# A change to a kernel

A Trainium2 kernel in raw Bass. Each change is traced through the code before it is run; then its result is given, and at the end why.

## The inputs

From the reference program:

~~~python
kernel_name = 'mk_xattn_ffn_d2_seqx_r4_03ad41'
~~~

The reference program's inputs, by name, type and shape:

~~~text
x: float32 [4, 512, 512]
ctx_512: float32 [4, 512, 128]
L0_xattn_Wq: float32 [128, 128]
L0_xattn_Wk: float32 [128, 128]
L0_xattn_gamma_raw: float32 []
L0_ffn_gate_w: float32 [8, 512]
L0_ffn_w1: float32 [8, 352, 512]
L0_ffn_w2: float32 [8, 512, 352]
L0_ffn_w3: float32 [8, 352, 512]
L0_ffn_sw1: float32 [704, 512]
L0_ffn_sw2: float32 [512, 704]
L0_ffn_sw3: float32 [704, 512]
L1_xattn_Wq: float32 [2048, 512]
L1_xattn_w_kc_q: float32 [16, 128, 384]
L1_xattn_w_kc_kv: float32 [16, 128, 128]
L1_xattn_W_qr: float32 [16, 384, 64]
L1_xattn_W_kr: float32 [16, 128, 64]
L1_xattn_Wo: float32 [512, 2048]
L1_ffn_w_gate: float32 [2048, 512]
L1_ffn_w_up: float32 [2048, 512]
L1_ffn_w_down: float32 [512, 2048]
~~~

## The kernel

This version passes the check below. Parts that the changes do not touch are left out, as marked.

~~~python
import concourse.bass as bass
from concourse import mybir
from contextlib import ExitStack
FP32 = mybir.dt.float32
FP16 = mybir.dt.float16
U32 = mybir.dt.uint32
ALU = mybir.AluOpType
ACT = mybir.ActivationFunctionType
AX = mybir.AxisListType
P = 128
B, S, D = 4, 512, 512
KD = D // P
NT = S // P
C = 128
TOPK = int(S * 0.3)
EPS = 1e-5
E = 8
# ... lines 18 to 24 left out
SC = 64.0
PSC = 1024.0
# ... lines 27 to 32 left out
def ds(start, size):
    return bass.ds(start, size)
def start_at_one(eng, *sems):
    for s in sems:
        eng.nop().then_inc(s, 1)
def after(eng, sem, n):
    eng.wait_ge(sem, n + 1)
class Scope:
    def __init__(self, nc, ctx):
        self.nc, self.ctx = nc, ctx
    def sb(self, name, shape, dt=FP32):
        return self.ctx.enter_context(self.nc.sbuf_tensor(name, shape, dt))
    def ps(self, name, shape=(P, 512), dt=FP32):
        return self.ctx.enter_context(self.nc.psum_tensor(name, list(shape), dt))
    def sem(self, name):
        return self.ctx.enter_context(self.nc.semaphore(name))
class LayerNorm:
    def __init__(self, sc, keep, tag, xn, psT, mv=None, rstd=None):
        self.k, self.xn, self.psT = keep, xn, psT
# ... lines 52 to 59 left out
        self.s_lo = sc.sem(f"{tag}_lo_ready")
# ... lines 61 to 67 left out
    def root(self, nc, a, b, done):
        a.wait_ge(self.s_var, done + 1)
        nc.scalar.activation(self.std[:, :], self.mv[:, :, 1], ACT.Sqrt,
                             bias=self.k.eps[:, 0:1]).then_inc(self.s_std, 1)
# ... lines 72 to 78 left out
    def vector(self, nc, v, b, done):
        self.stats(nc, v, b)
        self.inverse(nc, v, b, done)
        for n in range(NT + 1):
            if n < NT:
                if n >= 2:
                    v.wait_ge(self.s_xt, 4 * done + n - 1)
                nc.vector.tensor_scalar(self.xn[n % 2][:, :], self.k.x[:, 4 * b + n, :], self.mv[:, n, 0:1],
                                        self.rstd[:, n:n + 1], ALU.subtract, ALU.mult).then_inc(self.s_xn, 1)
            if n >= 1:
                m = n - 1
                v.wait_ge(self.s_hi, 4 * done + m + 1)
                nc.vector.tensor_tensor(self.k.xT[:, b, :, 1, m * P:(m + 1) * P],
                                        self.psT[m % 2][:, :].rearrange("p (k t) -> p k t", k=KD),
                                        self.k.xT[:, b, :, 0, m * P:(m + 1) * P],
                                        ALU.subtract).then_inc(self.s_lo, 1)
    def rows(self, nc, v, b, waits=True):
        self.inverse(nc, v, b, b)
        for n in range(NT):
            if waits and b > 0:
                v.wait_ge(self.s_xt, 4 * b - 3 + n)
            nc.vector.tensor_scalar(self.xn[n][:, :], self.k.x[:, 4 * b + n, :], self.mv[:, n, 0:1],
                                    self.rstd[:, n:n + 1], ALU.subtract, ALU.mult).then_inc(self.s_xn, 1)
    def highs(self, nc, a, b):
        for n in range(NT):
            a.wait_ge(self.s_xt, 4 * b + n + 1)
            nc.scalar.activation(self.k.xT[:, b, :, 0, n * P:(n + 1) * P],
                                 self.psT[n][:, :].rearrange("p (k t) -> p k t", k=KD),
                                 ACT.Copy).then_inc(self.s_hi, 1)
    def lows(self, nc, v, b):
        for n in range(NT):
            v.wait_ge(self.s_hi, 4 * b + n + 1)
            nc.vector.tensor_tensor(self.k.xT[:, b, :, 1, n * P:(n + 1) * P],
                                    self.psT[n][:, :].rearrange("p (k t) -> p k t", k=KD),
                                    self.k.xT[:, b, :, 0, n * P:(n + 1) * P],
                                    ALU.subtract).then_inc(self.s_lo, 1)
    def transposes(self, nc, pe, b, waits=True):
        for n in range(NT):
            pe.wait_ge(self.s_xn, 4 * b + n + 1)
            if waits and b > 0:
                pe.wait_ge(self.s_lo, 4 * b - 3 + n)
# ... lines 120 to 123 left out
    def scalar(self, nc, a, b, done):
        self.root(nc, a, b, done)
        for n in range(NT):
            a.wait_ge(self.s_xt, 4 * done + n + 1)
            nc.scalar.activation(self.k.xT[:, b, :, 0, n * P:(n + 1) * P],
                                 self.psT[n % 2][:, :].rearrange("p (k t) -> p k t", k=KD),
                                 ACT.Copy).then_inc(self.s_hi, 1)
    def tensor(self, nc, pe, done):
        for n in range(NT):
            pe.wait_ge(self.s_xn, 4 * done + n + 1)
            if n >= 2:
                after(pe, self.s_lo, 4 * done + n - 1)
            for k in range(KD):
                last = nc.tensor.transpose(self.psT[n % 2][:, k * P:(k + 1) * P],
                                           self.xn[n % 2][:, k * P:(k + 1) * P], self.k.ident[:, :])
            last.then_inc(self.s_xt, 1)
def split_matmuls(nc, out, pairs):
    n = len(pairs)
    for i, (lhs, rhs) in enumerate(pairs):
        nc.tensor.matmul(out, lhs(0), rhs(0), start=i == 0, stop=False)
        nc.tensor.matmul(out, lhs(0), rhs(1), start=False, stop=False)
        last = nc.tensor.matmul(out, lhs(1), rhs(0), start=False, stop=i == n - 1)
    return last
class Keep:
# ... lines 148 to 155 left out
    def normed(self, sc, tag):
        self.xT = sc.sb(f"xT_{tag}", [P, B, KD, 2, S], FP16)
    def attention(self, sc):
        self.wvo = sc.sb("wvo", [P, H, 2, D], FP16)
        self.wqc = sc.sb("wqc", [P, H // 2, KD, 2, 2 * R], FP16)
        self.wkr = sc.sb("wkr", [P, H, 2, 2 * R], FP16)
        self.kvs = sc.sb("kvs", [P, 2 * B, 2, S], FP16)
class Scratch:
    def __init__(self, nc):
        t = lambda name, shape, dt: nc.dram_tensor(name, shape, dt).ap()
        self.wqc = t("wqc_scratch", (H // 2, P, KD * 2 * 2 * R), FP16)
        self.wvo = t("wvo_scratch", (H, P, 2 * D), FP16)
        self.wkr = t("wkr_scratch", (H, P, 4 * R), FP16)
# ... lines 169 to 175 stand in the diff
        wq, wk = sc.sb("wq0", [P, P]), sc.sb("wk0", [P, P])
        gam = sc.sb("gam", [P, 8])
        GR, GS, OMG, HG = (gam[:, i:i + 1] for i in range(4))
        gate_raw = sc.sb("gate_raw", [P, KD, E])
        gate32 = sc.sb("gate32", [P, KD, E])
# ... lines 181 to 185 left out
        xn = [rest[:, i, :] for i in range(NT)]
# ... lines 187 to 212 left out
        st_q = [sc.sb(f"st_q{i}", [P, KD, 2, 2, R], FP16) for i in range(2)]
# ... lines 214 to 217 left out
        c_q, c_vo, c_kr = sc.sb("c_q", [P, KD, R]), sc.sb("c_vo", [P, D]), sc.sb("c_kr", [P, R])
# ... lines 219 to 222 left out
        ps_proj = sc.ps("ps_proj")
        ps_sim = [sc.ps(f"ps_sim{i}") for i in range(2)]
        ps_T = [sc.ps(f"ps_T{i}") for i in range(2)]
        ps_wc = sc.ps("ps_wc")
        ps_wq = sc.ps("ps_wq")
        ps_vo = sc.ps("ps_vo")
        ps_bad = ps_wc
        ln = LayerNorm(sc, keep, "ln1", xn, ps_T + ps_sim, mv1, rstd1)
# ... lines 231 to 235 left out
        s_qps, s_qk = sc.sem("proj_in_psum"), sc.sem("proj_in_sbuf")
        s_sps, s_sim = sc.sem("sim_in_psum"), sc.sem("sim_in_sbuf")
        s_sgm, s_mask, s_at = sc.sem("sigmoid_done"), sc.sem("masked"), sc.sem("A_transposed")
        s_blend, s_blend_t = sc.sem("blended"), sc.sem("blended_tile")
        s_var0, s_std0 = sc.sem("var0_ready"), sc.sem("std0_ready")
        s_raw = [sc.sem(f"prep_raw{i}") for i in range(2)]
        s_wcps, s_wc = sc.sem("wc_in_psum"), sc.sem("wc_in_sbuf")
        s_pps, s_p32 = sc.sem("prep_in_psum"), sc.sem("prep_in_sbuf")
        s_phi, s_plo = sc.sem("prep_hi"), sc.sem("prep_lo")
        s_rope_in, s_rope, s_rhi, s_rlo = sc.sem("rope_in"), sc.sem("rope_done"), sc.sem("rope_hi"), sc.sem("rope_lo")
        s_tab = sc.sem("rope_tables")
        s_gate = sc.sem("gate_split")
        s_wst = [sc.sem(f"weights_stored{i}") for i in range(2)]
# ... lines 249 to 259 stand in the diff
            sp.dma_start(GR, d["gamma"]).then_inc(s_gam, 16)
            for b in range(B):
                sp.dma_start(keep.x[:, 4 * b:4 * b + 4, :],
                             d["x"][b * S:(b + 1) * S, :].rearrange("(t p) n -> p t n", p=P)).then_inc(s_x, 16)
            sp.dma_start(gate_raw[:, :, :], d["gate_wT"].rearrange("(k p) e -> p k e", p=P)).then_inc(s_gw, 16)
            sp.wait_ge(s_zero, 1)
            def load_head(h, par):
                rows = ds(h * P, P)
# ... lines 268 to 273 left out
            def batch(b, more):
                for hh in range(4):
                    pp = hh // 2
                    if more or hh < 2:
                        after(sp, s_phi, 12 * b + 3 * hh + 3)
                        load_head(4 * b + hh + 2, hh % 2)
                    if hh % 2:
                        pair = 2 * b + pp
                        after(sp, s_plo, 2 * pair + 2)
                        sp.dma_start(scratch.wqc[pair, :, :], st_q[pp][:, :, :, :, :].rearrange("p k l h r -> p (k l h r)")).then_inc(s_wst[pp], 16)
                        sp.dma_start(scratch.wvo[ds(2 * pair, 2), :, :].rearrange("h p n -> p h n"),
                                     st_v[pp][:, :, :, :].rearrange("p h l n -> p h (l n)")).then_inc(s_wst[pp], 16)
                        sp.dma_start(scratch.wkr[ds(2 * pair, 2), :, :].rearrange("h p n -> p h n"),
                                     st_k[pp][:, :, :, :, :].rearrange("p h l a r -> p h (l a r)")).then_inc(s_wst[pp], 16)
                for u in range(2):
                    rows = scratch.xs[ds((2 * b + u) * (TILES // E * P), TILES // E * P), :]
                    sp.dma_start(rows.rearrange("(t p) n -> p t n", p=P),
                                 zeros[:, :].unsqueeze(1).to_broadcast([P, TILES // E, D])).then_inc(s_zst, 16)
                for u in range(2):
                    sp.wait_ge(s_rlo, 2 * b + u + 1)
                    sp.dma_start(scratch.kvs[2 * b + u, :, :],
                                 st_c[u][:, :, :].rearrange("p l n -> p (l n)")).then_inc(s_cst[u], 16)
            for par in range(2):
                load_head(par, par)
            with sp.Fori(0, B - 1) as b:
                batch(b, True)
            batch(B - 1, False)
            for pp in range(2):
                sp.wait_ge(s_wst[pp], 48 * B + 1)
                sp.wait_ge(s_cst[pp], 16 * B + 1)
            sp.wait_ge(s_zst, 16 * E)
        @block.gpsimd
        def _(pool):
# ... lines 307 to 322 left out
            nc.gpsimd.tensor_tensor(gate_w[:, :, 1, :], gate32[:, :, :], gate_w[:, :, 0, :],
                                    ALU.subtract).then_inc(s_gate, 1)
            with pool.Fori(0, 2) as i:
# ... lines 326 to 328 left out
                for par in range(2):
                    for hh in range(4):
# ... lines 331 to 338 left out
                        last.then_inc(s_plo, 1)
                    for u in range(2):
# ... lines 341 to 353 left out
                        nc.gpsimd.tensor_tensor(st_c[u][:, 1, :], rope[:, :], st_c[u][:, 0, :],
                                                ALU.subtract).then_inc(s_rlo, 1)
                        pool.drain()
        @block.scalar
        def _(a):
# ... lines 359 to 361 left out
            def similarities(b):
                for w, T in enumerate((QT, KT)):
                    a.wait_ge(s_qps, 2 * b + w + 1)
                    nc.scalar.activation(T[:, :], ps_proj[:, :], ACT.Copy).then_inc(s_qk, 1)
                for n in range(NT):
                    a.wait_ge(s_sps, 4 * b + n + 1)
                    nc.scalar.activation(sim[:, b % 2, n, :], ps_sim[n % 2][:, :], ACT.Copy,
                                         scale=1.0 / (float(C // 4) ** 0.5 * 4)).then_inc(s_sim, 1)
            def deviations(b):
# ... lines 371 to 373 left out
                nc.scalar.activation(std0[:, :], mv0[:, :, 1], ACT.Sqrt, bias=keep.eps[:, 0:1]).then_inc(s_std0, 1)
            def batch(b, more):
                after(a, s_blend, b)
                nc.scalar.activation(A[:, :, :], sim[:, b % 2, :, :], ACT.Sigmoid).then_inc(s_sgm, 1)
                for hh in range(4):
# ... lines 379 to 381 left out
                    nc.scalar.activation(wc[:, :], ps_wc[:, 0:R], ACT.Copy).then_inc(s_wc, 1)
                    a.wait_ge(s_pps, n + 1)
                    after(a, s_plo, n)
                    nc.scalar.activation(c_q[:, :, :], ps_wq[:, 0:KD * R].rearrange("p (k r) -> p k r", k=KD),
                                         ACT.Copy, scale=SC)
                    nc.scalar.activation(c_vo[:, :], ps_vo[:, :], ACT.Copy, scale=SC).then_inc(s_p32, 1)
                    nc.scalar.activation(c_kr[:, :], r_kr[q][:, :], ACT.Copy, scale=SC)
                    a.drain()
                    pp, e = hh // 2, hh % 2
                    after(a, s_wst[pp], 48 * b)
                    nc.scalar.activation(st_q[pp][:, :, 0, e, :], c_q[:, :, :], ACT.Copy).then_inc(s_phi, 1)
                    nc.scalar.activation(st_v[pp][:, e, 0, :], c_vo[:, :], ACT.Copy).then_inc(s_phi, 1)
                    nc.scalar.activation(st_k[pp][:, e, 0, :, :], c_kr[:, :].unsqueeze(1).to_broadcast([P, 2, R]),
                                         ACT.Copy).then_inc(s_phi, 1)
                if more:
                    similarities(b + 1)
                ln.root(nc, a, b, b)
# ... lines 399 to 404 stand in the diff
                    after(a, s_cst[u], 16 * b)
                    nc.scalar.activation(st_c[u][:, 0, :], rope[:, :], ACT.Copy).then_inc(s_rhi, 1)
            similarities(0)
            deviations(0)
            with a.Fori(0, B - 1) as b:
# ... lines 410 to 424 left out
        def search(v, b, par):
# ... lines 426 to 431 left out
            for k in range(PROBES):
# ... lines 433 to 444 left out
                if k == 0:
                    nc.vector.tensor_scalar(off[:, :], cur[:, 1, :], TARGET, 1.0 / DENSITY, ALU.subtract, ALU.mult)
# ... lines 447 to 512 left out
        def _(v):
# ... lines 514 to 518 left out
            def batch(b, more):
# ... lines 520 to 546 left out
                v.nop().then_inc(s_blend, 1)
                ln.stats(nc, v, b)
                if more:
                    row_stats(v, b + 1, (b + 1) % 2)
                ln.rows(nc, v, b, waits=False)
                ln.lows(nc, v, b)
            with v.Fori(0, B - 1) as b:
                batch(b, True)
            batch(B - 1, False)
        @block.tensor
        def _(pe):
            pe.wait_ge(s_ctx, 16)
# ... lines 559 to 564 stand in the diff
                after(pe, s_qk, 2 * b + 2)
                for n in range(NT):
                    if n >= 2:
                        pe.wait_ge(s_sim, 4 * b + n - 1)
                    nc.tensor.matmul(ps_sim[n % 2][:, :], QT[:, n * P:(n + 1) * P], KT[:, :],
                                     start=True, stop=True).then_inc(s_sps, 1)
            def batch(b, more):
                for hh in range(4):
# ... lines 573 to 575 left out
                    after(pe, s_wc, n)
# ... lines 577 to 580 left out
                    after(pe, s_p32, n)
                    nc.tensor.matmul(ps_vo[:, :], r_kckv[q][:, :], r_wo[q][:, :], start=True, stop=True)
                    after(pe, s_wc, n + 1)
                    for k in range(KD):
                        last = nc.tensor.matmul(ps_wq[:, k * R:(k + 1) * R], r_wq[q][:, k * P:(k + 1) * P],
                                                wc[:, :], start=True, stop=True)
                    last.then_inc(s_pps, 1)
                pe.wait_ge(s_bad, b + 1)
                nc.tensor.matmul(ps_bad[0:1, 0:1], bad[:, 0:1], ones[:, 0:1], start=True, stop=True).then_inc(s_badsum, 1)
                if more:
                    similarities(b + 1)
                pe.wait_ge(s_mask, 4 * b + 4)
                for n in range(NT):
                    if n >= 2:
                        pe.wait_ge(s_blend_t, 4 * b + n - 1)
                    for m in range(NT):
                        last = nc.tensor.transpose(ps_T[n % 2][:, m * P:(m + 1) * P],
                                                   A[:, m, n * P:(n + 1) * P], keep.ident[:, :])
                    last.then_inc(s_at, 1)
                pe.wait_ge(s_blend_t, 4 * b + 4)
# ... lines 601 to 615 stand in the diff
        iota_i = sc.sb("iota_i", [P, TILES], mybir.dt.int32)
        iota = sc.sb("iota", [P, TILES])
        marks = sc.sb("marks", [P, T])
        tri = sc.sb("tri", [P, P])
        ones = sc.sb("ones_pp", [P, P])
        hot = sc.sb("hot", [P, 2, T, E])
        both = sc.sb("both", [P, T, E])
        cum = [sc.sb(f"cum{i}", [P, T, E]) for i in range(2)]
        total = sc.sb("total", [P, T, E])
        fill = sc.sb("fill", [P, E, T])
        nt = sc.sb("nt", [P, E])
        end = [sc.sb(f"end{i}", [P, E]) for i in range(2)]
        past = sc.sb("past", [P, TILES, E])
        tef = sc.sb("tef", [P, TILES])
# ... lines 630 to 652 stand in the diff
            nc.tensor.matmul(ps_in[:, 0:T * E], tri[:, :], rhs, start=True, stop=True)
            nc.tensor.matmul(ps_all[:, 0:T * E], ones[:, :], rhs, start=True, stop=True).then_inc(s_cnt, 1)
        @block.gpsimd
        def _(pool):
            nc.gpsimd.iota(iota_i[:, :], pattern=[[1, TILES]], base=0, channel_multiplier=0)
            nc.gpsimd.memset(ones[:, :], 1.0)
            pool.drain()
            nc.gpsimd.tensor_copy(iota[:, :], iota_i[:, :])
            nc.gpsimd.affine_select(out=tri[:, :], in_=ones[:, :], compare_op=ALU.is_gt, fill=0.0, base=0,
# ... lines 662 to 679 stand in the diff
            for t in range(T):
                nc.vector.max_index(i8[:, t, :], m8[:, t, :], s8[:, t, :])
            v.drain()
            nc.vector.tensor_tensor(s8[:, :, :], s8[:, :, :], m8[:, :, 0:1].to_broadcast([P, T, E]),
                                    ALU.subtract).then_inc(s_cen, 1)
            nc.vector.tensor_copy(if8[:, :, :], i8[:, :, 0:2])
            v.drain()
            v.wait_ge(s_iota, 1)
            it = iota[:, 0:E].unsqueeze(1).to_broadcast([P, T, E])
            for c in range(2):
# ... lines 690 to 695 stand in the diff
                nc.vector.tensor_tensor(prod[:, c, :, :], hot[:, c, :, :], s8[:, :, :], ALU.mult)
            v.drain()
            nc.vector.tensor_scalar(tot[:, :], tot[:, :], SC, None, ALU.mult)
            nc.vector.tensor_reduce(keep.gates[:, :, :], prod[:, :, :, :], AX.X, ALU.add)
            v.drain()
# ... lines 701 to 704 left out
            v.wait_ge(s_cnt, 1)
            al = ps_all[:, 0:T * E].rearrange("p (t e) -> p t e", e=E)
# ... lines 707 to 709 left out
            for k in range(4):
                w, src, dst = 1 << k, cum[k % 2], cum[(k + 1) % 2]
                nc.vector.tensor_copy(dst[:, 0:w, :], src[:, 0:w, :])
                nc.vector.tensor_tensor(dst[:, w:T, :], src[:, w:T, :], src[:, 0:T - w, :], ALU.add)
                v.drain()
            nc.vector.tensor_tensor(fill[:, :, :], cum[0][:, T - 1, :].unsqueeze(2).to_broadcast([P, E, T]),
                                    marks[:, :].unsqueeze(1).to_broadcast([P, E, T]), ALU.is_gt)
# ... lines 717 to 730 left out
            nc.vector.tensor_tensor(nt[:, :], end[1][:, :], nt[:, :], ALU.subtract)
            nc.vector.tensor_tensor(cum[0][:, :, :], cum[0][:, :, :], total[:, :, :], ALU.subtract)
# ... lines 733 to 735 left out
            nc.vector.tensor_tensor(cum[0][:, :, :], cum[0][:, :, :],
                                    ps_in[:, 0:T * E].rearrange("p (t e) -> p t e", e=E), ALU.add)
# ... lines 738 to 757 left out
def stage_experts(nc, keep, scratch, w13, w2, raw, s_raw):
    with ExitStack() as ctx:
        sc = Scope(nc, ctx)
# ... lines 761 to 763 left out
        xT = [sc.sb(f"e_xT{i}", [P, KD, 2, P], FP16) for i in range(2)]
# ... lines 765 to 791 left out
        def _(sp):
            def load(t, q):
                sp.dma_start(xr[q][:, :], scratch.xs[ds(t * P, P), :]).then_inc(s_x[q], 16)
# ... lines 795 to 799 left out
            def turn(t, q, r, weights):
# ... lines 801 to 807 left out
                if has(t, "down"):
                    sp.wait_ge(s_y, t - 1)
                    sp.dma_start(scratch.ys[ds((t - 2) * P, P), :], y[q][:, :]).then_inc(s_st[q], 16)
# ... lines 811 to 824 left out
        def _(a):
            def split(e, q0, half):
                for m in range(3):
                    q = (q0 + m) % 2
                    a.wait_ge(s_raw[q], 16 * (half[m] + 1))
                    nc.scalar.activation(split_dst(e, m, 0), split_src(q, m), ACT.Copy, scale=SC).then_inc(s_whi, 1)
            def incoming(t, q):
# ... lines 832 to 834 left out
                nc.scalar.activation(xT[q][:, :, 0, :], psX[:, :].rearrange("p (k t) -> p k t", k=KD),
                                     ACT.Copy).then_inc(s_xhi, 1)
# ... lines 837 to 839 left out
            def turn(t, q, r, weights):
# ... lines 841 to 844 left out
                if has(t, "up"):
# ... lines 846 to 848 left out
                    nc.scalar.activation(h32[q][:, 0:HV], psG[q][:, 0:HV], ACT.Silu, scale=1.0 / SC).then_inc(s_silu, 1)
                if has(t, "h"):
# ... lines 851 to 853 left out
                    nc.scalar.activation(hT[1 - q][:, 0, :, :], psH[:, 0:HE].rearrange("p (j t) -> p j t", j=NJ0),
                                         ACT.Copy).then_inc(s_hhi, 1)
                if has(t, "down"):
# ... lines 857 to 859 left out
                    nc.scalar.activation(y[q][:, :], psD[q][:, :], ACT.Copy).then_inc(s_y, 1)
            turns(a, turn)
        @block.vector
        def _(v):
            def split(e, q0):
                for m in range(3):
                    v.wait_ge(s_whi, 3 * e + m + 1)
                    nc.vector.scalar_tensor_tensor(split_dst(e, m, 1), split_src((q0 + m) % 2, m), SC,
                                                   split_dst(e, m, 0), ALU.mult, ALU.subtract).then_inc(s_wlo, 1)
            def incoming(t, q):
                v.wait_ge(s_xhi, t + 1)
                nc.vector.tensor_tensor(xT[q][:, :, 1, :], psX[:, :].rearrange("p (k t) -> p k t", k=KD),
                                        xT[q][:, :, 0, :], ALU.subtract).then_inc(s_xlo, 1)
            split(0, 0)
            incoming(0, 0)
            def turn(t, q, r, weights):
# ... lines 876 to 883 left out
                if has(t, "h"):
                    v.wait_ge(s_hhi, t)
                    nc.vector.tensor_tensor(hT[1 - q][:, 1, :, :], psH[:, 0:HE].rearrange("p (j t) -> p j t", j=NJ0),
                                            hT[1 - q][:, 0, :, :], ALU.subtract).then_inc(s_hlo, 1)
            turns(v, turn)
        @block.tensor
        def _(pe):
# ... lines 891 to 900 left out
            def turn(t, q, r, weights):
                if has(t, "in"):
                    incoming(t + 1, 1 - q, r + q)
                if has(t, "up"):
# ... lines 905 to 910 left out
                    for m, bank in enumerate((psG, psU)):
                        last = split_matmuls(nc, bank[q][:, 0:HV],
                                             [(lambda hl, k=k: xT[q][:, k, hl, :],
                                               lambda hl, k=k: wup[m][:, e, hl, k, :]) for k in range(KD)])
# ... lines 915 to 923 left out
                if has(t, "down"):
# ... lines 925 to 928 left out
                    split_matmuls(nc, psD[q][:, :],
                                  [(lambda hl, j=j: hT[q][:, hl, j, :],
                                    lambda hl, j=j: wdn[:, e, hl, j, :]) for j in range(NJ0)]).then_inc(s_dn, 1)
# ... lines 932 to 938 left out
def ffn_load_group(sp, raw, s_raw, w13, w2, g, NJ):
    for m in range(3):
        ffn_load(sp, raw, s_raw, w13, w2, g, m, NJ)
def stage_ffn(nc, keep, tag, w13, w2, NG, NJ, pool_program=None, norm=False, first=None,
              ahead_load=None, out=None):
    HW = NJ * P
    with ExitStack() as ctx:
        sc = Scope(nc, ctx)
# ... lines 947 to 952 left out
        with ExitStack() as ps_ctx:
# ... lines 954 to 961 left out
            ln = LayerNorm(sc, keep, "ln3", [sc.sb(f"ln3_xn{n}", [P, D]) for n in range(NT)], psD) if norm else None
# ... lines 963 to 985 left out
            def split_hi(a, g, par, m):
                a.wait_ge(s_raw[m], 16 * g + 16)
                nc.scalar.activation(split_dst(par, m)[:, 0, :], raw[m][:, :], ACT.Copy, scale=SC).then_inc(s_whi, 1)
            def split_lo(v, g, par, m):
                v.wait_ge(s_whi, 3 * g + m + 1)
                nc.vector.scalar_tensor_tensor(split_dst(par, m)[:, 1, :], raw[m][:, :], SC, split_dst(par, m)[:, 0, :],
                                               ALU.mult, ALU.subtract).then_inc(s_wlo, 1)
            @block.scalar
            def _(a):
# ... lines 995 to 1001 left out
                def pair(i, last):
                    for par in range(2):
                        g = 2 * i + par
                        for b in range(B):
# ... lines 1006 to 1009 left out
                            for j in range(NJ):
# ... lines 1011 to 1015 left out
                                nc.scalar.activation(sg[q][:, :], psG[q][:, :], ACT.Silu, scale=1.0 / SC).then_inc(s_silu, 1)
# ... lines 1017 to 1032 left out
            def _(v):
# ... lines 1034 to 1042 left out
                def take(u, b):
                    for t in range(NT):
                        v.wait_ge(s_down, 4 * u + t + 1)
                        xs = keep.x[:, 4 * b + t, :]
                        nc.vector.scalar_tensor_tensor(xs, psD[t][:, :], 1.0 / SC, xs, ALU.mult, ALU.add).then_inc(s_acc, 1)
                def pair(i, last):
                    for par in range(2):
                        g = 2 * i + par
                        for b in range(B):
# ... lines 1052 to 1056 left out
                            for j in range(NJ):
# ... lines 1058 to 1070 left out
                                nc.vector.tensor_tensor(hh[:, j, 1, :], h32[q][:, :], hh[:, j, 0, :],
                                                        ALU.subtract).then_inc(s_h, 1)
# ... lines 1073 to 1090 left out
            def _(pe):
                def up(u, g, par, b):
                    if b == 0:
                        pe.wait_ge(s_wlo, 3 * g + 2)
                    if norm and isinstance(g, int) and g == 0:
                        pe.wait_ge(ln.s_lo, 4 * b + 4)
                    for j in range(NJ):
# ... lines 1098 to 1103 left out
                        for m, bank in enumerate((psG, psU)):
                            w = wup[par][m]
                            last = split_matmuls(nc, bank[q][:, :],
                                                 [(lambda hl, k=k: w[:, hl, k, j * P:(j + 1) * P],
                                                   lambda hl, k=k: keep.xT[:, b, k, hl, :]) for k in range(KD)])
                        last.then_inc(s_up, 1)
                def down(u, g, par, b):
# ... lines 1111 to 1113 left out
                    for t in range(NT):
                        if not (isinstance(u, int) and u == 0):
                            pe.wait_ge(s_acc, 4 * (u - 1) + t + 1)
                        if norm and isinstance(u, int) and u < B:
                            pe.wait_ge(ln.s_lo, min(4 * (u + 2), 4 * (B - 1)) + t + 1)
                        split_matmuls(nc, psD[t][:, :],
                                      [(lambda hl, j=j: hT[b % 2][:, j, hl, t * P:(t + 1) * P],
                                        lambda hl, j=j: wdn[par][:, hl, j, :]) for j in range(NJ)]).then_inc(s_down, 1)
# ... lines 1122 to 1144 left out
def kvs_back(sp, keep, scratch, b, sem):
    for n in (b, B + b):
        sp.dma_start(keep.kvs[:, n, :, :].rearrange("p l s -> p (l s)"), scratch.kvs[n, :, :]).then_inc(sem, 16)
def wqc_back(sp, keep, scratch, start, end, sem):
    sp.dma_start(keep.wqc[:, start:end, :, :, :].rearrange("p h k l r -> p h (k l r)"),
                 scratch.wqc[start:end, :, :].rearrange("h p r -> p h r")).then_inc(sem, 16)
def stage_combine(nc, keep, scratch):
    with ExitStack() as ctx:
        sc = Scope(nc, ctx)
        xn = [sc.sb(f"ln2_xn{n}", [P, D]) for n in range(NT)]
# ... lines 1155 to 1158 left out
        ln = LayerNorm(sc, keep, "ln2", xn, ps_T)
        block = ctx.enter_context(nc.Block())
        @block.sync
        def _(sp):
            kvs_back(sp, keep, scratch, 0, s_w)
            sp.dma_start(keep.wkr[:, :, :, :].rearrange("p h l r -> p h (l r)"),
                         scratch.wkr[:, :, :].rearrange("h p r -> p h r")).then_inc(s_w, 16)
# ... lines 1166 to 1192 left out
def stage_attention(nc, keep, scratch):
    with ExitStack() as ctx:
        sc = Scope(nc, ctx)
# ... lines 1196 to 1213 left out
        xn = sc.sb("at_xn", [P, D])
# ... lines 1215 to 1239 left out
        def _(sp):
            wqc_back(sp, keep, scratch, 2, H // 2, s_wqc)
            sp.dma_start(keep.wvo[:, :, :, :].rearrange("p h l n -> p h (l n)"),
                         scratch.wvo[:, :, :].rearrange("h p n -> p h n")).then_inc(s_wvo, 16)
# ... lines 1244 to 1255 left out
        def _(pe):
            def queries(b, k):
                bb, h = head(b, k)
                split_matmuls(nc, psQK[:, :], [(lambda hl, c=c: keep.wqc[:, h // 2, c, hl, :],
                                                lambda hl, c=c: keep.xT[:, bb, c, hl, :])
                                               for c in range(KD)]).then_inc(s_qps, 1)
            def keys(b, k):
                bb, h = head(b, k)
                split_matmuls(nc, psQK[:, :], [(lambda hl: keep.wkr[:, h, hl, :],
                                                lambda hl: keep.kvs[:, bb, hl, :])]).then_inc(s_kps, 1)
# ... lines 1266 to 1342 left out
        def _(a):
            def queries(b, k):
# ... lines 1345 to 1348 left out
                nc.scalar.activation(Q[k % 4 + 1][R:P, :], psQK[R:P, :], ACT.Copy, scale=1.0 / SC).then_inc(s_qhi, 1)
            def keys(b, k):
# ... lines 1351 to 1353 left out
                nc.scalar.activation(KH[k % 2][:, :], psQK[:, :], ACT.Copy, scale=1.0 / SC).then_inc(s_khi, 1)
            def step(b, k, more):
                G = H * b + k
                for st in range(NT):
# ... lines 1358 to 1360 left out
                    if st == 0 and more and k in (6, 8, 10, 12):
                        n = (k - 6) // 2
                        a.wait_ge(s_xt, 4 * b + n + 1)
                        nc.scalar.activation(keep.xT[:, b + 1, :, 0, n * P:(n + 1) * P],
                                             psQK[:, :].rearrange("p (k t) -> p k t", k=KD), ACT.Copy).then_inc(s_xhi, 1)
                    if st == 2 and more and k == 4:
                        a.wait_ge(s_var, b + 1)
                        nc.scalar.activation(xstd[:, :], xmv[:, :, 1], ACT.Sqrt, bias=keep.eps[:, 0:1]).then_inc(s_std, 1)
                    if st == 2 and has(b, k + 1, 0):
                        keys(b, k + 1)
                    if has(b, k, st):
                        a.wait_ge(s_max, jj + 1)
                        upto(a, s_pn, jj - 3)
                        nc.scalar.activation(p32[st][:, :], psS[st % 2][:, :], ACT.Exp, bias=nmx[:, st:st + 1],
                                             accum_out=rsum[:, st:st + 1]).then_inc(s_exp, 1)
                    if has(b, k, st - 3):
# ... lines 1377 to 1381 left out
                        nc.scalar.activation(pT[hp][:, :, :, t * P:(t + 1) * P], psP[t % 2][:, :, :, :],
                                             ACT.Copy).then_inc(s_ev, 1)
                    if has(b, k, st - 1):
# ... lines 1385 to 1387 left out
                        nc.scalar.activation(pn[t][:, 0, :], p32[t][:, :], ACT.Copy, scale=rinv[:, t:t + 1]).then_inc(s_phi, 1)
                    if st == 2 and has(b, k - 2, 0):
# ... lines 1390 to 1392 left out
                        nc.scalar.activation(cx[:, 0, h % (2 * HG), :], psC[k % 2][:, :], ACT.Copy,
                                             scale=1.0 / PSC).then_inc(s_chi, 1)
# ... lines 1395 to 1398 left out
        def _(v):
            def queries(b, k):
# ... lines 1401 to 1404 left out
                nc.vector.scalar_tensor_tensor(q1[0:R, :], psQK[R:P, :], 1.0 / SC, q1[R:P, :],
                                               ALU.mult, ALU.subtract).then_inc(s_qlo, 1)
            def keys(b, k):
                v.wait_ge(s_khi, H * b + k + 1)
                nc.vector.scalar_tensor_tensor(KL[k % 2][:, :], psQK[:, :], 1.0 / SC, KH[k % 2][:, :],
                                               ALU.mult, ALU.subtract).then_inc(s_klo, 1)
            def step(b, k, more):
                G = H * b + k
                for st in range(NT):
# ... lines 1414 to 1418 left out
                    if has(b, k, st - 1):
                        r = rinv[:, (st - 1) % 4:(st - 1) % 4 + 1]
                        v.wait_ge(s_exp, jj)
# ... lines 1422 to 1424 left out
                    if has(b, k, st - 2):
                        t = (st - 2) % 4
                        v.wait_ge(s_phi, jj - 1)
                        nc.vector.scalar_tensor_tensor(pn[t][:, 1, :], p32[t][:, :], rinv[:, t:t + 1], pn[t][:, 0, :],
                                                       ALU.mult, ALU.subtract).then_inc(s_pn, 1)
# ... lines 1430 to 1433 left out
                    if st == 0 and has(b, k - 3, 0):
                        h = head(b, k - 3)[1]
                        v.wait_ge(s_chi, G - 2)
                        nc.vector.scalar_tensor_tensor(cx[:, 1, h % (2 * HG), :], psC[(k + 1) % 2][:, :], 1.0 / PSC,
                                                       cx[:, 0, h % (2 * HG), :], ALU.mult, ALU.subtract).then_inc(s_clo, 1)
# ... lines 1439 to 1452 left out
                    if more and k == 4 and st == 3:
                        v.wait_ge(s_std, b + 1)
                        nc.vector.reciprocal(xrstd[:, :], xstd[:, :])
                    if more and k in (5, 7, 9, 11) and st == 1:
                        n = (k - 5) // 2
                        nc.vector.tensor_scalar(xn[:, :], keep.x[:, 4 * b + 4 + n, :], xmv[:, n, 0:1], xrstd[:, n:n + 1],
                                                ALU.subtract, ALU.mult).then_inc(s_xn, 1)
                    if more and k in (6, 8, 10, 12) and st == 0:
                        n = (k - 6) // 2
                        v.wait_ge(s_xhi, 4 * b + n + 1)
                        nc.vector.tensor_tensor(keep.xT[:, b + 1, :, 1, n * P:(n + 1) * P],
                                                psQK[:, :].rearrange("p (k t) -> p k t", k=KD),
                                                keep.xT[:, b + 1, :, 0, n * P:(n + 1) * P], ALU.subtract).then_inc(s_xlo, 1)
                    if st == 1 and has(b, k - 7, 0):
# ... lines 1467 to 1469 left out
                        nc.vector.scalar_tensor_tensor(xs, psO[:, :], 1.0 / SC, xs, ALU.mult, ALU.add).then_inc(s_acc, 1)
# ... lines 1471 to 1475 left out
        sc = Scope(nc, ctx)
# ... lines 1477 to 1484 left out
def build(nc, d, out, stages=9):
    scratch = Scratch(nc)
    with ExitStack() as ctx:
        sc = Scope(nc, ctx)
        keep = Keep(sc)
        with ExitStack() as c0:
            e_raw, s_eraw = expert_raw(Scope(nc, c0))
            with ExitStack() as c1:
                s1 = Scope(nc, c1)
# ... lines 1494 to 1505 stand in the diff
                            for c in range(2):
                                nc.gpsimd.indirect_dma_start(scratch.xs[:, :],
                                                             bass.IndirectOffsetOnAxis(keep.place[:, c, t:t + 1], 0),
                                                             xn[:, t, :], None).then_inc(s_rows, 16)
                        pool.wait_ge(s_rows, 32 * B * NT)
# ... lines 1511 to 1515 left out
            if stages >= 2:
                stage_experts(nc, keep, scratch, d["w13_e"], d["w2_e"], e_raw, s_eraw)
        if stages >= 2:
            keep.normed(sc, "later")
            with ExitStack() as c2:
                keep.attention(Scope(nc, c2))
                stage_combine(nc, keep, scratch)
                if stages >= 3:
                    stage_attention(nc, keep, scratch)
# ... lines 1525 to 1591 left out
~~~

## The check

Each version is built for the chip and then run in the instruction-level simulator with its race detector on. The run must end, and the outputs must be finite and agree with the reference within bounds. A version can fail by a data race, a semaphore race, a deadlock, NaN or inf, wrong values, a read of memory that it has not written, or a refusal by the build. The simulator fills memory that was never written with NaN and refuses most reads of bytes that still belong to an earlier tile.

## Change 1, to the kernel above

~~~diff
--- before.py
+++ after.py
@@ -169,7 +169,7 @@
         self.kvs = t("kvs_scratch", (2 * B, P, 2 * S), FP16)
         self.xs = t("expert_inputs", (TILES * P, D), FP32)
         self.ys = t("expert_outputs", (TILES * P, D), FP32)
-def stage_adjacency(nc, keep, d, scratch, gate_w, mv1, rstd1):
+def stage_adjacency(nc, keep, d, scratch, gate_w, mv1, rstd1, s8):
     with ExitStack() as ctx:
         sc = Scope(nc, ctx)
         ctxT = sc.sb("ctxT", [P, B, S])
@@ -249,11 +249,12 @@
         s_cst = [sc.sem(f"context_stored{i}") for i in range(2)]
         s_zero, s_zst = sc.sem("zeros_ready"), sc.sem("zeros_stored")
         s_vars, s_sds = sc.sem("row_var"), sc.sem("row_sd")
+        s_sc, s_s8 = sc.sem("router_scores_in_psum"), sc.sem("router_scores_in_sbuf")
         s_bad, s_badsum = sc.sem("bad_rows"), sc.sem("bad_rows_summed")
         block = ctx.enter_context(nc.Block())
         @block.sync
         def _(sp):
-            start_at_one(sp, ln.s_lo, s_phi, s_rhi, s_blend, s_qk, s_wc, s_plo, s_p32, *s_wst, *s_cst)
+            start_at_one(sp, ln.s_lo, s_s8, s_phi, s_rhi, s_blend, s_qk, s_wc, s_plo, s_p32, *s_wst, *s_cst)
             sp.dma_start(ctxT[:, :, :], d["ctxT"].rearrange("b p s -> p b s")).then_inc(s_ctx, 16)
             sp.dma_start(wq[:, :], d["wq0T"]).then_inc(s_w0, 16)
             sp.dma_start(wk[:, :], d["wk0T"]).then_inc(s_w0, 16)
@@ -399,6 +400,9 @@
                 if more:
                     deviations(b + 1)
                 ln.highs(nc, a, b)
+                a.wait_ge(s_sc, b + 1)
+                nc.scalar.activation(s8[:, ds(4 * b, NT), :], ps_proj[:, 0:NT * E].rearrange("p (t e) -> p t e", e=E),
+                                     ACT.Copy, scale=1.0 / SC).then_inc(s_s8, 1)
                 for u in range(2):
                     n = 2 * b + u
                     a.wait_ge(s_rope, n + 1)
@@ -559,6 +563,7 @@
             pe.wait_ge(s_w0, 32)
             pe.wait_ge(s_id, 1)
             def similarities(b):
+                after(pe, s_s8, b)
                 for w, W in enumerate((wq, wk)):
                     after(pe, s_qk, 2 * b + w)
                     nc.tensor.matmul(ps_proj[:, :], W[:, :], ctxT[:, b, :], start=True, stop=True).then_inc(s_qps, 1)
@@ -601,15 +606,23 @@
                 if more:
                     pe.wait_ge(s_sim, 4 * b + 8)
                 ln.transposes(nc, pe, b, waits=False)
+                if not more:
+                    after(pe, s_qk, 2 * b + 2)
+                pe.wait_ge(s_gate, 1)
+                pe.wait_ge(ln.s_lo, 4 * b + 5)
+                for n in range(NT):
+                    last = split_matmuls(nc, ps_proj[:, n * E:(n + 1) * E],
+                                         [(lambda hl, k=k, n=n: keep.xT[:, b, k, hl, n * P:(n + 1) * P],
+                                           lambda hl, k=k: gate_w[:, k, hl, :]) for k in range(KD)])
+                last.then_inc(s_sc, 1)
             similarities(0)
             with pe.Fori(0, B - 1) as b:
                 batch(b, True)
             batch(B - 1, False)
-def stage_router(nc, keep, gate_w, mv1, rstd1, xn, load_ahead):
+def stage_router(nc, keep, s8, mv1, rstd1, xn, load_ahead):
     T = B * NT
     with ExitStack() as ctx:
         sc = Scope(nc, ctx)
-        s8 = sc.sb("scores8", [P, T, E])
         m8 = sc.sb("sorted8", [P, T, E])
         i8 = sc.sb("index8", [P, T, E], U32)
         if8 = sc.sb("index8f", [P, T, 2])
@@ -630,23 +643,17 @@
         prod = sc.sb("prod", [P, 2, T, E])
         placef = sc.sb("placef", [P, 2, T])
         tot = sc.sb("tot", [P, T])
-        ps = sc.ps("ps_router")
+        shift = sc.sb("shift", [P, T])
+        s_shift = sc.sem("shift_ready")
         ps_in, ps_all = sc.ps("ps_before"), sc.ps("ps_total")
-        s_ps, s_cen, s_exp, s_iota, s_hot, s_cnt = (sc.sem(n) for n in (
-            "router_scores", "router_centred", "router_exp", "iota_ready", "choices_ready", "choices_counted"))
+        s_cen, s_exp, s_iota, s_hot, s_cnt = (sc.sem(n) for n in (
+            "router_centred", "router_exp", "iota_ready", "choices_ready", "choices_counted"))
         block = ctx.enter_context(nc.Block())
         @block.sync
         def _(sp):
             load_ahead(sp)
         @block.tensor
         def _(pe):
-            with pe.Fori(0, B) as b:
-                for n in range(NT):
-                    col = ds((4 * b + n) * E, E)
-                    last = split_matmuls(nc, ps[:, col],
-                                         [(lambda hl, k=k, n=n: keep.xT[:, b, k, hl, n * P:(n + 1) * P],
-                                           lambda hl, k=k: gate_w[:, k, hl, :]) for k in range(KD)])
-                last.then_inc(s_ps, 1)
             pe.wait_ge(s_iota, 1)
             pe.wait_ge(s_hot, 1)
             rhs = both[:, :, :].rearrange("p t e -> p (t e)")
@@ -662,18 +669,19 @@
                                     pattern=[[1, P]], channel_multiplier=-1)
             pool.drain()
             nc.gpsimd.tensor_scalar(marks[:, :], iota[:, 0:T], float(P), 1.0, ALU.mult, ALU.mult).then_inc(s_iota, 1)
+            for t in range(T // 2, T):
+                nc.gpsimd.tensor_scalar(xn[:, t, :], keep.x[:, t, :], mv1[:, t, 0:1], rstd1[:, t:t + 1],
+                                        ALU.subtract, ALU.mult)
         @block.scalar
         def _(a):
             a.wait_ge(s_cen, 1)
             nc.scalar.activation(s8[:, :, :], s8[:, :, :], ACT.Exp).then_inc(s_exp, 1)
+            a.wait_ge(s_shift, 1)
+            for t in range(T // 2):
+                nc.scalar.activation(xn[:, t, :], keep.x[:, t, :], ACT.Identity, bias=shift[:, t:t + 1],
+                                     scale=rstd1[:, t:t + 1])
         @block.vector
         def _(v):
-            for t in range(T):
-                nc.vector.tensor_scalar(xn[:, t, :], keep.x[:, t, :], mv1[:, t, 0:1], rstd1[:, t:t + 1],
-                                        ALU.subtract, ALU.mult)
-            v.wait_ge(s_ps, B)
-            nc.vector.tensor_scalar(s8[:, :, :], ps[:, 0:T * E].rearrange("p (t e) -> p t e", e=E), 1.0 / SC, None, ALU.mult)
-            v.drain()
             for t in range(T):
                 nc.vector.max(m8[:, t, :], s8[:, t, :])
             v.drain()
@@ -690,6 +698,7 @@
                 nc.vector.tensor_tensor(hot[:, c, :, :], it, if8[:, :, c:c + 1].to_broadcast([P, T, E]), ALU.is_equal)
             v.drain()
             nc.vector.tensor_tensor(both[:, :, :], hot[:, 0, :, :], hot[:, 1, :, :], ALU.add).then_inc(s_hot, 1)
+            nc.vector.scalar_tensor_tensor(shift[:, :], mv1[:, :, 0], -1.0, rstd1[:, :], ALU.mult, ALU.mult).then_inc(s_shift, 1)
             v.wait_ge(s_exp, 1)
             nc.vector.tensor_reduce(tot[:, :], s8[:, :, :], AX.X, ALU.add)
             for c in range(2):
@@ -1494,12 +1503,13 @@
                 keep.normed(s1, "ffn0")
                 gate_w = s1.sb("gate_w_split", [P, KD, 2, E], FP16)
                 mv1, rstd1 = s1.sb("mv1", [P, B * NT, 2]), s1.sb("rstd1", [P, B * NT])
-                stage_adjacency(nc, keep, d, scratch, gate_w, mv1, rstd1)
+                s8 = s1.sb("router_scores8", [P, B * NT, E])
+                stage_adjacency(nc, keep, d, scratch, gate_w, mv1, rstd1, s8)
                 if stages >= 2:
                     xn = s1.sb("xn_rows", [P, B * NT, D])
                     s_rows = s1.sem("rows_scattered")
                     f_raw, s_fraw = ffn_raw(s1, "f0", NJ0)
-                    stage_router(nc, keep, gate_w, mv1, rstd1, xn, lambda sp: ffn_load_group(
+                    stage_router(nc, keep, s8, mv1, rstd1, xn, lambda sp: ffn_load_group(
                         sp, f_raw, s_fraw, d["w13_s"], d["w2_s"], 0, NJ0))
                     def scatter(pool):
                         for t in range(B * NT):
~~~

### Trace

1. The diff in order.
 - The `stage_adjacency` signature gains `s8`.
 - New semaphores `s_sc` and `s_s8`; `s_s8` joins the `start_at_one` list.
 - Scalar `batch`: after `ln.highs`, a wait on `s_sc`, then a copy of `ps_proj[:, 0:32]` into `s8[:, 4b:4b+4, :]`, which increments `s_s8`.
 - Tensor `similarities(b)`: a new first line `after(pe, s_s8, b)`.
 - Tensor `batch`: after `ln.transposes`, waits on `s_qk` (last batch only), `s_gate` and `ln.s_lo`, then router matmuls into `ps_proj`, which increment `s_sc`.
 - `stage_router`: its own `s8`, bank `ps`, semaphore `s_ps` and router matmuls go; `shift` and `s_shift` arrive.
 - Row normalisation into `xn` moves from vector to gpsimd (rows 8 to 15) and scalar (rows 0 to 7).
 - `build`: `router_scores8` is allocated in `s1` and passed to both stages.

2. Start values. `start_at_one` runs `eng.nop().then_inc(s, 1)` for each listed semaphore, so `s_s8` gets 1 from the sync engine. `after(eng, sem, n)` is `eng.wait_ge(sem, n + 1)`, so `after(pe, s_s8, n)` means "n real increments have arrived". The only real increment of `s_s8` is the scalar copy, one per batch. Both names are new in this diff, so no omitted unchanged line can increment them. `s_sc` is not primed; `a.wait_ge(s_sc, b + 1)` needs b+1 real increments and gets one from each tensor batch. That pair of counts matches in itself.

3. The scores' inputs. `pe.wait_ge(ln.s_lo, 4 * b + 5)`: `ln.s_lo` is primed with 1 and `ln.lows` adds 4 per batch. Batch 0 needs 5 = 1 + 4; batch 2 needs 13 = 1 + 12; batch 3 needs 17 = 1 + 16. Each low waits for its high through `s_hi`, so both halves of `keep.xT[:, b]` are there. `pe.wait_ge(s_gate, 1)` is met by the gpsimd subtract that writes `gate_w[:, :, 1, :]`, the residual of the high half. Vector's `lows` need only the transposes and scalar's highs, both of which precede the score matmuls. No cycle arises inside this part.

4. Is `ps_proj` free when scores are written? With `more`, `pe.wait_ge(s_sim, 4 * b + 8)` stands earlier in the batch. The scalar engine reaches its `sim` copies only after both copies from `ps_proj`, and the sims also depend on QT and KT through `s_qk`. In the last batch `after(pe, s_qk, 2 * b + 2)` gives `wait_ge(9)` at b = 3; the total is 1 + 8 = 9. Both paths cover the QT and KT copies, which read `ps_proj` earlier. The four score groups are issued one after another over disjoint columns of one bank. Each group's opening matmul has `start=True`; the PSUM page of the Trainium skill says this clears written-bits, not data, and no earlier group is still accumulating. The values survive.

5. Is `ps_proj` protected from the next `similarities` write? This is the purpose of `after(pe, s_s8, b)`. The question is which trip each count refers to. The tensor program runs `similarities(0)`, then for each batch: heads, bad-row matmul, `similarities(b + 1)` if `more`, the A transposes, `ln.transposes`, the scores, `last.then_inc(s_sc, 1)`.
 - `similarities(0)`: `wait_ge(s_s8, 1)`. The prime supplies 1. Passes.
 - Batch 0 calls `similarities(1)`: `after(pe, s_s8, 1)` is `wait_ge(s_s8, 2)`. The value is 1 from the prime, plus real increments for batches whose scores have been copied.
 - No scores exist yet: batch 0's score matmuls stand after this call on the same queue.

6. Can the scalar engine supply the second increment anyway? Its batch 0 copy follows `a.wait_ge(s_sc, b + 1)`, which is `wait_ge(s_sc, 1)`. The only increment of `s_sc` is the tensor engine's `last.then_inc(s_sc, 1)` at the end of batch 0. The tensor queue is held at `wait_ge(s_s8, 2)`, before that instruction. The scalar engine in fact stops earlier still: its `similarities(b + 1)` waits `a.wait_ge(s_qps, 2 * b + w + 1)`, called with 1, so `s_qps >= 3`, while only two projections have been issued. Tensor waits for scalar and scalar waits for tensor.

7. Does the register form of b alter this? In `pe.Fori(0, B - 1)` the first trip has b = 0 and passes b + 1 = 1. For a middle trip b = 1, the call is `similarities(2)`, wanting 3, with at most 1 + 1 = 2 available; the gap of one is the same. For b = 2 it wants 4 with at most 3. The last batch makes no call. Compare `after(pe, s_qk, 2 * b + w)`: for `similarities(1)`, w = 0 it wants 3 = 1 + 2, supplied by `similarities(0)`, which has already been issued. That count is offset correctly because its producer belongs to the previous similarity call; the producer for `s_s8` belongs to the current batch's tail. So the cycle is closed on the first trip.

8. Does something fail before the wait? Until `similarities(1)` the tensor work is the old work. The scalar copy and the scores have not run. PSUM in adjacency stays at eight banks: proj, two sim, two T, wc, wq, vo. The router drops one bank.

9. The router part, briefly. `s8` is 16 x 8 x 4 = 512 bytes per partition, `shift` 64 bytes; growth is small. `shift` is -mean times rstd, written by vector from `mv1` and `rstd1` and signalled by `s_shift`; `ACT.Identity` with scale rstd gives x·rstd - mean·rstd, equal to the old expression. The scalar side reads it after `s_shift >= 1`. Gpsimd writes rows 8 to 15 and scalar rows 0 to 7, all SBUF operands, disjoint. The vector engine reads `s8` without a wait, from the preceding stage; the scalar copy's order with that read rests on the block end, whose code is not printed. That point is never reached.

10. Weighing. The count in step 5 fails on every schedule: tensor needs `s_s8 >= 2` in batch 0 and only 1 can arrive, since the missing increment depends on tensor work behind the wait. The other places closed or lie after it. The forecast is a deadlock in the first batch of the adjacency stage. The remaining doubt is a build refusal over an operand or over space, for which the printed lines give no sign.

Verdict before the run: it deadlocks (chance of passing: 2 in 100).

### Result

The version deadlocked.

~~~text
DeadlockException: Deadlock detected!
simulate(): machine quiescent with 10 timeline(s) still parked — deadlock:
  Core 0: ACT waits for PE, PE waits for ACT.
  The program has branches, so an instruction said to be still to come may never run.
  Core 0: ACT is stuck at I-655 (Activation, kernel.py:366): proj_in_psum (Sem116) is 2 and must be >= 3. PE I-1641 (Matmult, kernel.py:569) would add 1, but comes 2 instructions after I-19867, where PE is stuck; 1 more instruction would add to it.
  Core 0: PE is stuck at I-19867 (FusedRegOps, just before kernel.py:569): router_scores_in_sbuf (Sem150) is 1 and must be >= 2. ACT I-751 (Activation, kernel.py:404) would add 1, but comes 29 instructions after I-655, where ACT is stuck; 1 more instruction would add to it.
  Core 0: SP is stuck at I-287 (DMACopy, kernel.py:295): rope_lo (Sem138) is 0 and must be >= 1. PL I-436 (TensorTensor, kernel.py:355) would add 1, but PL is stuck at it; 3 more instructions would add to it.
  Core 0: PL is stuck at I-436 (TensorTensor, kernel.py:355): rope_hi (Sem137) is 1 and must be >= 2. ACT I-762 (Activation, kernel.py:410) woul
~~~

## Trying a fix

Step 5 found this, with step 6: PE's message, `router_scores_in_sbuf` 1 and must be >= 2, is `after(pe, s_s8, b)` called with 1; ACT's `proj_in_psum` 2, needing 3, is its partner. In batch b the wait must count only the b earlier batches' copies.

~~~diff
--- before.py
+++ after.py
@@ -564,5 +564,4 @@
             pe.wait_ge(s_id, 1)
             def similarities(b):
-                after(pe, s_s8, b)
                 for w, W in enumerate((wq, wk)):
                     after(pe, s_qk, 2 * b + w)
@@ -593,4 +592,5 @@
                 pe.wait_ge(s_bad, b + 1)
                 nc.tensor.matmul(ps_bad[0:1, 0:1], bad[:, 0:1], ones[:, 0:1], start=True, stop=True).then_inc(s_badsum, 1)
+                after(pe, s_s8, b)
                 if more:
                     similarities(b + 1)
~~~

Batch 0 needs only the prime, and batches 1 to 3 need 2, 3 and 4, all supplied by the preceding score copies. The wait stands before every reuse of `ps_proj`, the last batch's scores included. No count of increments or allocation changes. The main risk is a second fault in the router's normalisation or the handover of `s8`, which the deadlock hid; their printed operands and waits look sound. Chance of passing: 86 in 100.

The patched version passed the check.

The pass confirms that a count of b earlier score copies breaks the cycle and leaves no race on `ps_proj` that the simulator sees; the patched version was not run on a chip. It does not show that the moved wait is what guards the bank. It cures the fault and keeps the change whole. Outside `if more:` the wait also runs in batch 3, where it adds no order: scalar's sigmoid and highs, queued behind the batch 2 copy, already hold tensor back. Inside `if more:` would do as well. In batches 1 and 2 the order also seems to be there already: tensor's `after(pe, s_wc, n + 1)` in the head loop needs that batch's `wc` copies, which scalar queues behind the previous batch's score copy. This takes `n` to be the running head number 4b + hh, which is set in lines left out.

## Why change 1 failed

A wait must not need an increment that depends, directly or through another engine, on work behind the wait on its own queue. Here the increment is scalar's, but it needs tensor's score matmuls, which stand behind tensor's wait. For `similarities(b + 1)`, called from batch b, the newest such score copy is batch b - 1's. Before the change `ps_proj` had only the QT and KT copies as readers, counted by `s_qk`, and the scores had the router's own bank.

By the code the cycle is real, and the Trainium skill's page on debugging hangs names an unsatisfiable set of semaphore waits as a usual cause, so a chip would hang too (not run).

The trace in hindsight. The forecast was right, and steps 5 and 6 decided it. Step 9 leaves vector's read of `s8`, which has no wait of its own, to "the block end, whose code is not printed"; the failing run never reached it. The patched version keeps that read and the simulator accepts it, which settles nothing for a chip. Step 10's doubt about a build refusal is settled: the kernel built and ran until it parked.

To carry over. When a wait is put inside a helper that is called with b + 1 from batch b, substitute the argument and check that the required increment does not depend on work that the same queue issues after that call, such as the tail of the same batch. Where the wait guards a reused PSUM bank, count it for the last batch whose reader must already be done.
